# A change to a kernel

A Trainium2 kernel in raw Bass. Each change is traced through the code before it is run; then its result is given, and at the end why.

## The inputs

From the reference program:

~~~python
kernel_name = 'mk_dlrm_tower_d1_rec_r8_3c3762'
~~~

The reference program's inputs, by name, type and shape:

~~~text
r_dense_features: float32 [2048, 128]
ids: int32 [2048, 26]
tbl_0: float32 [125000, 128]
tbl_1: float32 [1250, 128]
tbl_2: float32 [1250, 128]
tbl_3: float32 [1250, 128]
tbl_4: float32 [1250, 128]
tbl_5: float32 [12500, 128]
tbl_6: float32 [1000, 128]
tbl_7: float32 [12500, 128]
tbl_8: float32 [1000, 128]
tbl_9: float32 [1250, 128]
tbl_10: float32 [1000, 128]
tbl_11: float32 [1000, 128]
tbl_12: float32 [12500, 128]
tbl_13: float32 [1250, 128]
tbl_14: float32 [12500, 128]
tbl_15: float32 [12500, 128]
tbl_16: float32 [12500, 128]
tbl_17: float32 [1000, 128]
tbl_18: float32 [1250, 128]
tbl_19: float32 [1000, 128]
tbl_20: float32 [12500, 128]
tbl_21: float32 [1000, 128]
tbl_22: float32 [12500, 128]
tbl_23: float32 [1250, 128]
tbl_24: float32 [1250, 128]
tbl_25: float32 [1000, 128]
W_top1: float32 [607, 512]
b_top1: float32 [512]
W_top2: float32 [512, 256]
b_top2: float32 [256]
W_top3: float32 [256, 1]
~~~

## The kernel

This version passes the check below.

~~~python
from contextlib import ExitStack
import concourse.bass as bass
from concourse import mybir
BATCH, TABLES, D = 2048, 26, 128
HALF, TILE, SPG = 256, 128, 4
JT = TILE // SPG
GPH = HALF // SPG
NHALF = BATCH // HALF
SLOTS = TABLES + 1
COLS = TABLES
ROWS = 32
PAIRS = TABLES * (TABLES + 1) // 2
FCH = 3
FK = PAIRS // FCH
H1, H2 = 512, 256
M1, M2 = H1 // 128, H2 // 128
HOT_ROWS = 1000
HOT_CH = 8
HOT_K = HOT_ROWS // HOT_CH
HOT = [6, 8, 10, 11, 17, 19, 21]
GATHERED = [t for t in range(TABLES) if t not in HOT]
ORDER = GATHERED + HOT
NG, NH = len(GATHERED), len(HOT)
TGROUPS = [list(range(a, min(a + 4, NG))) for a in range(0, NG, 4)]
GR = len(TGROUPS)
GB = JT // 4
UNITS = 2
HB = (NH + 1) // 2
RAW = 3
BACK, PAIR, LAYER1, LAYER2, LAYER3, USES = 0, 7, 9, 11, 12, 13
DRAINS = "vavavav" "vv" "aa" "a" "v"
def drained_before(i):
    return DRAINS[:i].count("v"), DRAINS[:i].count("a")
def width(c):
    return TABLES - c
def first_pair(c):
    return sum(width(i) for i in range(c))
def build(nc, ids_tiles, ids_hot, dense_t, tables, w1_dense, w1_pairs, b1, w2, b2, w3, y):
    fp32, f32r, i32 = mybir.dt.float32, mybir.dt.float32r, mybir.dt.int32
    ALU, ACT = mybir.AluOpType, mybir.ActivationFunctionType
    ctx = ExitStack()
    with ctx:
        def sb(name, shape, dt=fp32):
            return ctx.enter_context(nc.sbuf_tensor(name, shape, dt))
        def sem(name):
            return ctx.enter_context(nc.semaphore(name))
        ids_sb = sb("ids_sb", [128, 2 * NHALF + 2, TABLES], i32)
        index = sb("index", [128, 2, TABLES], i32)
        ids_cast = sb("ids_cast", [128, NH * HALF], i32)
        dense = sb("dense", [D, HALF])
        dense_hi, dense_lo = sb("dense_hi", [D, HALF], f32r), sb("dense_lo", [D, HALF], f32r)
        emb = sb("emb", [128, 2, NG * D])
        embT = sb("embT", [D, 2, JT, SPG, ROWS])
        onehot = sb("onehot", [128, UNITS, HOT_CH, HALF], f32r)
        hot_hi = sb("hot_hi", [HOT_K, NH, HOT_CH * D], f32r)
        hot_lo = sb("hot_lo", [HOT_K, NH, HOT_CH * D], f32r)
        row_id = sb("row_id", [128, HOT_CH])
        row_id_i = sb("row_id_i", [128, HOT_CH], i32)
        dots = sb("dots", [128, COLS, GPH])
        pairs_all = sb("pairs", [128, SPG, PAIRS])
        pairs = pairs_all[0:GPH, :, :]
        pairs_hi, pairs_lo = sb("pairs_hi", [FK, FCH, HALF], f32r), sb("pairs_lo", [FK, FCH, HALF], f32r)
        w1d_hi, w1d_lo = sb("w1d_hi", [128, H1], f32r), sb("w1d_lo", [128, H1], f32r)
        w1p_hi, w1p_lo = sb("w1p_hi", [FK, FCH * H1], f32r), sb("w1p_lo", [FK, FCH * H1], f32r)
        w2_hi, w2_lo = sb("w2_hi", [128, M1 * H2], f32r), sb("w2_lo", [128, M1 * H2], f32r)
        w3s = sb("w3s", [128, M2])
        b1s = sb("b1s", [128, M1])
        b2s = sb("b2s", [128, M2])
        h1 = sb("h1", [128, M1 * HALF])
        h1_hi, h1_lo = sb("h1_hi", [128, M1 * HALF], f32r), sb("h1_lo", [128, M1 * HALF], f32r)
        h2 = sb("h2", [128, M2, HALF])
        ys = sb("ys", [128, NHALF * 2])
        ident = sb("ident", [128, 128])
        scrap = sb("scrap", [1, 4])
        raw = [dots[:, :, :].rearrange("p c g -> p (c g)"), pairs_all[:, :, :].rearrange("p s f -> p (s f)"), h1]
        def bank(name):
            return ctx.enter_context(nc.psum_tensor(name, [128, 512], fp32))
        turn_ps = [bank(f"turn_ps{i}") for i in range(2)]
        hot_ps = [bank(f"hot_ps{i}") for i in range(2)]
        dots_ps = [bank(f"dots_ps{i}") for i in range(2)]
        misc_ps = [bank(f"misc_ps{i}") for i in range(2)]
        s_ids, s_out = sem("s_ids"), sem("s_out")
        s_consts = sem("s_consts")
        s_dense = sem("s_dense")
        s_cast = [sem(f"s_cast{i}") for i in range(2)]
        s_raw = [sem(f"s_raw{i}") for i in range(RAW)]
        s_fold = sem("s_fold")
        s_ident, s_rowid, s_rowid_f = sem("s_ident"), sem("s_rowid"), sem("s_rowid_f")
        split_hi, split_lo = sem("split_hi"), sem("split_lo")
        index_ready = [sem(f"index_ready{t}") for t in range(2)]
        gathered = [sem(f"gathered{t}") for t in range(2)]
        turn_full = sem("turn_full")
        turned = sem("turned")
        dense_in = sem("dense_in")
        dense_split_hi, dense_split = sem("dense_split_hi"), sem("dense_split")
        onehot_ready, hot_done = sem("onehot_ready"), sem("hot_done")
        hot_in = sem("hot_in")
        dots_full = sem("dots_full")
        dots_v, dots_a = sem("dots_v"), sem("dots_a")
        misc_full = sem("misc_full")
        misc_v, misc_a = sem("misc_v"), sem("misc_a")
        pairs_hi_ready = sem("pairs_hi_ready")
        h1_hi_ready, h1_ready = sem("h1_hi_ready"), sem("h1_ready")
        block = ctx.enter_context(nc.Block())
        def rows(slot, first, count):
            return embT[:, slot, :, :, first:first + count]
        def dots_part(t, b, s):
            at = t * JT + 4 * b
            return dots[32 * s:32 * s + 32, :, at:at + 4]
        def dots_bank(b, s):
            v = dots_ps[b % 2][32 * s:32 * s + 32, :].rearrange("p (g c) -> p c g", g=4)
            return v[:, s * 32:s * 32 + COLS, :]
        jobs = [(n % RAW, HOT_K, HOT_CH * D, hot_hi[:, n, :], hot_lo[:, n, :]) for n in range(NH)]
        jobs.append((2, 128, M1 * H2, w2_hi[:, :], w2_lo[:, :]))
        jobs.append((1, FK, 2 * H1, w1p_hi[:, 0:2 * H1], w1p_lo[:, 0:2 * H1]))
        jobs.append((2, FK, H1, w1p_hi[:, 2 * H1:3 * H1], w1p_lo[:, 2 * H1:3 * H1]))
        jobs.append((1, 128, H1, w1d_hi[:, :], w1d_lo[:, :]))
        NJ, FOLD = len(jobs), len(jobs) - 1
        def staged(eng, j):
            slot, parts, size = jobs[j][:3]
            eng.wait_ge(s_raw[slot], 16 * sum(job[0] == slot for job in jobs[:j + 1]))
            if j == FOLD:
                eng.wait_ge(s_fold, 1)
            return raw[slot][0:parts, 0:size]
        @block.sync
        def _(sp):
            def load_cast(part, half):
                a, b = (0, UNITS * HALF) if part == 0 else (UNITS * HALF, NH * HALF)
                src = ids_hot[bass.ds(half, 1), a:b]
                sp.dma_start(ids_cast[:, a:b], bass.AP(src.tensor, src.offset, [[0, 128], [1, b - a]]))\
                  .then_inc(s_cast[part], 16)
            def load_dense(half):
                sp.dma_start(dense[:, :], dense_t[bass.ds(half, 1), :, :].rearrange("a d n -> d (a n)"))\
                  .then_inc(s_dense, 16)
            sources = [tables[t].rearrange("(p c) d -> p (c d)", c=HOT_CH) for t in HOT]
            sources.append(w2.rearrange("(a p) n -> p a n", p=128))
            sources.append(w1_pairs[0:2 * FK, :].rearrange("(a p) n -> p a n", a=2))
            sources.append(w1_pairs[2 * FK:3 * FK, :])
            sources.append(w1_dense.rearrange("(a p) n -> p a n", a=2))
            def load_job(j):
                slot, parts, size = jobs[j][:3]
                before = [i for i in range(j) if jobs[i][0] == slot]
                if before:
                    sp.wait_ge(split_lo, before[-1] + 1)
                if j == NH:
                    sp.wait_ge(split_lo, NH)
                if j == FOLD:
                    size = 2 * H1
                out = raw[slot][0:parts, 0:size]
                if len(sources[j].shape) == 3:
                    out = out.rearrange("p (a n) -> p a n", a=sources[j].shape[1])
                sp.dma_start(out, sources[j]).then_inc(s_raw[slot], 16)
            sp.dma_start(ids_sb[:, 0:2 * NHALF, :], ids_tiles).then_inc(s_ids, 16)
            load_cast(0, 0)
            load_job(0)
            load_job(1)
            load_cast(1, 0)
            load_job(2)
            load_dense(0)
            sp.dma_start(w3s[:, :], w3).then_inc(s_consts, 16)
            sp.dma_start(b1s[:, :], b1).then_inc(s_consts, 16)
            sp.dma_start(b2s[:, :], b2).then_inc(s_consts, 16)
            for j in range(3, NH):
                load_job(j)
                if j == 3:
                    sp.wait_ge(onehot_ready, UNITS)
                    load_cast(0, 1)
            for j in range(NH, NJ):
                load_job(j)
            with sp.Fori(0, NHALF) as k:
                sp.wait_ge(onehot_ready, NH * (k + 1))
                load_cast(1, k + 1)
                sp.wait_ge(dense_split, k + 1)
                load_dense(k + 1)
                sp.wait_ge(onehot_ready, NH * (k + 1) + UNITS)
                load_cast(0, k + 2)
            sp.wait_ge(misc_v, DRAINS.count("v") * NHALF + 1)
            sp.dma_start(y, ys[:, :]).then_inc(s_out, 16)
            sp.wait_ge(s_out, 16)
            sp.wait_ge(s_cast[0], 16 * (NHALF + 2))
            sp.wait_ge(s_cast[1], 16 * (NHALF + 1))
            sp.wait_ge(s_dense, 16 * (NHALF + 1))
        @block.gpsimd
        def _(pool):
            pool.iota(row_id_i[:, :], [[1, HOT_CH]], base=0, channel_multiplier=HOT_CH).then_inc(s_rowid, 1)
            pool.memset(ident[:, :], 0.0).then_inc(s_ident, 1)
            pool.wait_ge(s_ident, 1)
            pool.affine_select(out=ident[:, :], in_=ident[:, :], compare_op=ALU.not_equal, fill=1.0,
                               base=0, pattern=[[-1, 128]], channel_multiplier=1).then_inc(s_ident, 1)
            with pool.Fori(0, NHALF) as k:
                for t in range(2):
                    pool.wait_ge(index_ready[t], k + 1)
                    pool.nop(nofuse=True)
                    for n, table in enumerate(GATHERED):
                        pool.indirect_dma_start(
                            emb[:, t, n * D:(n + 1) * D], None, tables[table],
                            bass.IndirectOffsetOnAxis(index[:, t, table:table + 1], 0)).then_inc(gathered[t], 16)
        @block.tensor
        def _(pe):
            def hot(k, n, first):
                b = n // 2
                if n % 2 == 0:
                    pe.wait_ge(hot_in, HB * k + b + 1)
                if first:
                    pe.wait_ge(split_lo, n + 1)
                pe.wait_ge(onehot_ready, NH * k + n + 1)
                out = hot_ps[b % 2][:, (n % 2) * HALF:(n % 2 + 1) * HALF]
                for c in range(HOT_CH):
                    for part in (hot_hi, hot_lo):
                        mm = nc.tensor.matmul(out, part[:, n, c * D:(c + 1) * D],
                                              onehot[0:HOT_K, n % UNITS, c, :],
                                              start=(c == 0 and part is hot_hi),
                                              stop=(c == HOT_CH - 1 and part is hot_lo))
                mm.then_inc(hot_done, 1)
            def turn(k, t, first, last):
                if first == 0:
                    pe.wait_ge(gathered[t], 16 * NG * (k + 1))
                for g, group in list(enumerate(TGROUPS))[first:last]:
                    u = t * GR + g
                    pe.wait_ge(turned, 2 * GR * k + u + 1)
                    for m, n in enumerate(group):
                        mm = nc.tensor.transpose(turn_ps[u % 2][:, m * 128:(m + 1) * 128],
                                                 emb[:, t, n * D:(n + 1) * D], ident[:, :])
                    mm.then_inc(turn_full, 1)
            def gram(k, t):
                pe.wait_ge(turned, 2 * GR * k + GR * (t + 1) + 2)
                pe.wait_ge(dense_in, k + 1)
                pe.wait_ge(hot_in, HB * (k + 1) + 2)
                for b in range(GB):
                    u = t * GB + b
                    pe.wait_ge(dots_v, 2 * GB * k + u + 1)
                    pe.wait_ge(dots_a, 2 * GB * k + u + 1)
                    for m in range(4):
                        group = embT[:, t, 4 * b + m, :, :]
                        out = dots_ps[b % 2][:, m * 128:(m + 1) * 128].rearrange("p (s c) -> p s c", s=SPG)
                        mm = nc.tensor.matmul(out[:, :, 0:COLS], group.rearrange("d s r -> d (s r)"),
                                              group[:, :, 0:COLS], start=True, stop=True)
                    mm.then_inc(dots_full, 1)
            def misc_bank(q, i):
                before = USES - 1 if i == 0 else USES - 2 if i == 1 else i - 2
                done = drained_before(before + 1)
                at = 1 if DRAINS[before] == "a" else 0
                n = DRAINS.count(DRAINS[before])
                pe.wait_ge((misc_v, misc_a)[at], n * q + (1 if i < 2 else done[at] + 1))
                return misc_ps[i % 2]
            def misc_drained(q, i):
                done = drained_before(i)
                pe.wait_ge(misc_v, DRAINS.count("v") * q + done[0] + 1)
                pe.wait_ge(misc_a, DRAINS.count("a") * q + done[1] + 1)
            def back(q, i):
                if i == 0:
                    pe.wait_ge(dots_v, 2 * GB * (q + 1) + 2)
                    pe.wait_ge(dots_a, 2 * GB * (q + 1) + 2)
                ps = misc_bank(q, BACK + i)
                pe.nop(nofuse=True)
                for m, c in enumerate(range(4 * i, min(4 * i + 4, COLS))):
                    mm = nc.tensor.transpose(ps[0:GPH, m * 128:(m + 1) * 128], dots[:, c, :], ident[:, :])
                mm.then_inc(misc_full, 1)
            def pair(q, i):
                if i == 0:
                    misc_drained(q, PAIR)
                ps = misc_bank(q, PAIR + i)
                pe.nop(nofuse=True)
                for f in range(2 * i, min(2 * i + 2, FCH)):
                    for s in range(SPG):
                        at = f % 2 * HALF + s * GPH
                        mm = nc.tensor.transpose(ps[0:FK, at:at + GPH], pairs[:, s, f * FK:(f + 1) * FK],
                                                 ident[0:GPH, 0:GPH])
                mm.then_inc(misc_full, 1)
            def split_product(out, chunks):
                terms = [term for w_hi, w_lo, x_hi, x_lo in chunks for term in ((w_hi, x_hi), (w_hi, x_lo), (w_lo, x_hi))]
                for n, (w, x) in enumerate(terms):
                    mm = nc.tensor.matmul(out, w, x, start=(n == 0), stop=(n == len(terms) - 1))
                return mm
            def layer1(q, i):
                if i == 0:
                    misc_drained(q, LAYER1)
                    pe.wait_ge(split_lo, NJ)
                    pe.wait_ge(dense_split, q + 1)
                ps = misc_bank(q, LAYER1 + i)
                for m in (2 * i, 2 * i + 1):
                    cols = slice(m * 128, (m + 1) * 128)
                    chunks = [(w1d_hi[:, cols], w1d_lo[:, cols], dense_hi[:, :], dense_lo[:, :])]
                    for f in range(FCH):
                        cols = slice(f * H1 + m * 128, f * H1 + (m + 1) * 128)
                        chunks.append((w1p_hi[:, cols], w1p_lo[:, cols], pairs_hi[:, f, :], pairs_lo[:, f, :]))
                    mm = split_product(ps[:, m % 2 * HALF:(m % 2 + 1) * HALF], chunks)
                mm.then_inc(misc_full, 1)
            def layer2(q, m):
                if m == 0:
                    pe.wait_ge(h1_ready, 2 * (q + 1))
                    misc_bank(q, LAYER2)
                ps = misc_ps[LAYER2 % 2]
                chunks = []
                for c in range(M1):
                    cols, x = slice(c * H2 + m * 128, c * H2 + (m + 1) * 128), slice(c * HALF, (c + 1) * HALF)
                    chunks.append((w2_hi[:, cols], w2_lo[:, cols], h1_hi[:, x], h1_lo[:, x]))
                mm = split_product(ps[:, m * HALF:(m + 1) * HALF], chunks)
                if m == M2 - 1:
                    mm.then_inc(misc_full, 1)
            def layer3(q):
                misc_drained(q, LAYER3)
                ps = misc_bank(q, LAYER3)
                for a in range(2):
                    for c in range(M2):
                        mm = nc.tensor.matmul(ps[:, a:a + 1], h2[:, c, a * 128:(a + 1) * 128], w3s[:, c:c + 1],
                                              start=(c == 0), stop=(c == M2 - 1))
                mm.then_inc(misc_full, 1)
            def half(k, first):
                q = None if first else k - 1
                for n in range(4):
                    hot(k, n, first)
                    if not first:
                        for i in range(2 * n, min(2 * n + 2, PAIR)):
                            back(q, i)
                turn(k, 0, 0, 2)
                hot(k, 4, first)
                turn(k, 0, 2, 4)
                if not first:
                    pair(q, 0)
                hot(k, 5, first)
                turn(k, 0, 4, GR)
                if not first:
                    pair(q, 1)
                if NH > 6:
                    hot(k, 6, first)
                if not first:
                    layer1(q, 0)
                if NH > 7:
                    hot(k, 7, first)
                if not first:
                    layer1(q, 1)
                gram(k, 0)
                turn(k, 1, 0, 2)
                if not first:
                    layer2(q, 0)
                turn(k, 1, 2, GR)
                if not first:
                    layer2(q, 1)
                gram(k, 1)
                if not first:
                    layer3(q)
            pe.wait_ge(s_ident, 2)
            half(0, True)
            pe.wait_ge(s_consts, 48)
            with pe.Fori(1, NHALF) as k:
                half(k, False)
            q = NHALF - 1
            for i in range(PAIR):
                back(q, i)
            for i in range(2):
                pair(q, i)
            for i in range(2):
                layer1(q, i)
            for m in range(M2):
                layer2(q, m)
            layer3(q)
        def misc_wait(eng, q, i):
            eng.wait_ge(misc_full, USES * q + i + 1)
        def back_out(eng, copy, q, i):
            misc_wait(eng, q, i)
            for m, c in enumerate(range(4 * i, min(4 * i + 4, COLS))):
                v = misc_ps[i % 2][0:GPH, m * 128:(m + 1) * 128].rearrange("g (s r) -> g s r", s=SPG)
                at = first_pair(c)
                last = copy(pairs[:, :, at:at + width(c)], v[:, :, c + 1:c + 1 + width(c)])
            last.then_inc(misc_v if DRAINS[i] == "v" else misc_a, 1)
        def pair_bank(i):
            w = (min(2 * i + 2, FCH) - 2 * i) * HALF
            return slice(2 * i * HALF, 2 * i * HALF + w), misc_ps[(PAIR + i) % 2][0:FK, 0:w]
        @block.scalar
        def _(act):
            def copy(out, in_):
                return nc.scalar.activation(out, in_, ACT.Copy)
            def split(j):
                data = staged(act, j)
                copy(jobs[j][3], data).then_inc(split_hi, 1)
            def hot_out(k, b):
                w = min(2, NH - 2 * b)
                act.wait_ge(hot_done, NH * k + 2 * b + w)
                for t in range(2):
                    v = hot_ps[b % 2][:, 0:w * HALF].rearrange("d (f t j s) -> d t j s f", f=w, t=2, j=JT)
                    out = copy(rows(t, 1 + NG + 2 * b, w), v[:, t])
                out.then_inc(hot_in, 1)
            def turn_out(k, t, first, last):
                for g, group in list(enumerate(TGROUPS))[first:last]:
                    u = t * GR + g
                    act.wait_ge(turn_full, 2 * GR * k + u + 1)
                    w = len(group)
                    v = turn_ps[u % 2][:, 0:w * 128].rearrange("d (f s j) -> d j s f", f=w, s=SPG)
                    copy(rows(t, 1 + group[0], w), v).then_inc(turned, 1)
            def dots_out(k, t, between={}):
                for b in range(GB):
                    if b in between:
                        between[b]()
                    act.wait_ge(dots_full, 2 * GB * k + t * GB + b + 1)
                    for s in (2, 3):
                        out = copy(dots_part(t, b, s), dots_bank(b, s))
                    out.then_inc(dots_a, 1)
            def pair_hi(q, i):
                misc_wait(act, q, PAIR + i)
                at, ps = pair_bank(i)
                copy(pairs_hi[:, :, :].rearrange("p f n -> p (f n)")[:, at], ps).then_inc(pairs_hi_ready, 1)
            def layer1_out(q, i):
                misc_wait(act, q, LAYER1 + i)
                for m in (2 * i, 2 * i + 1):
                    out = nc.scalar.activation(h1[:, m * HALF:(m + 1) * HALF],
                                               misc_ps[(LAYER1 + i) % 2][:, m % 2 * HALF:(m % 2 + 1) * HALF],
                                               ACT.Relu, bias=b1s[:, m:m + 1])
                out.then_inc(misc_a, 1)
            def layer1_hi(q, i):
                act.wait_ge(misc_a, DRAINS.count("a") * q + drained_before(LAYER1 + i + 1)[1] + 1)
                part = slice(2 * i * HALF, (2 * i + 2) * HALF)
                copy(h1_hi[:, part], h1[:, part]).then_inc(h1_hi_ready, 1)
            def layer2_out(q):
                misc_wait(act, q, LAYER2)
                for m in range(M2):
                    out = nc.scalar.activation(h2[:, m, :], misc_ps[LAYER2 % 2][:, m * HALF:(m + 1) * HALF],
                                               ACT.Relu, bias=b2s[:, m:m + 1])
                out.then_inc(misc_a, 1)
            def dense_hi_out(k):
                act.wait_ge(s_dense, 16 * (k + 1))
                copy(dense_hi[:, :], dense[:, :]).then_inc(dense_split_hi, 1)
            def half(k, first):
                q = None if first else k - 1
                for n in range(4):
                    if n % 2:
                        hot_out(k, n // 2)
                    if not first and 2 * n + 1 < PAIR:
                        back_out(act, copy, q, 2 * n + 1)
                turn_out(k, 0, 0, 4)
                if not first:
                    pair_hi(q, 0)
                turn_out(k, 0, 4, GR)
                hot_out(k, 2)
                if not first:
                    pair_hi(q, 1)
                if NH == 7:
                    hot_out(k, 3)
                if not first:
                    layer1_out(q, 0)
                    layer1_hi(q, 0)
                if NH == 8:
                    hot_out(k, 3)
                if not first:
                    layer1_out(q, 1)
                if first:
                    act.wait_ge(split_lo, NH)
                dots_out(k, 0, {1: lambda: first or layer1_hi(q, 1), 2: lambda: dense_hi_out(k)})
                if first:
                    for j in range(NH, NJ):
                        split(j)
                turn_out(k, 1, 0, GR)
                if not first:
                    layer2_out(q)
                dots_out(k, 1)
            for j in range(NH):
                split(j)
            act.wait_ge(s_consts, 48)
            half(0, True)
            with act.Fori(1, NHALF) as k:
                half(k, False)
            q = NHALF - 1
            for i in range(1, PAIR, 2):
                back_out(act, copy, q, i)
            for i in range(2):
                pair_hi(q, i)
            for i in range(2):
                layer1_out(q, i)
                layer1_hi(q, i)
            layer2_out(q)
        @block.vector
        def _(dve):
            def copy(out, in_):
                return nc.vector.tensor_copy(out, in_)
            def rest(out, full, high):
                return nc.vector.tensor_tensor(out, full, high, ALU.subtract)
            def split(j):
                data = staged(dve, j)
                dve.wait_ge(split_hi, j + 1)
                rest(jobs[j][4], data, jobs[j][3]).then_inc(split_lo, 1)
            def stage(t, tile):
                copy(index[:, t, :], ids_sb[:, bass.ds(tile, 1), :].rearrange("p a f -> p (a f)"))\
                    .then_inc(index_ready[t], 1)
            def stage_next(k, t):
                dve.wait_ge(turn_full, 2 * GR * k + GR * (t + 1))
                stage(t, 2 * k + t + 2)
            def one_hot(n, chunks=range(HOT_CH)):
                ids = ids_cast[0:HOT_K, n * HALF:(n + 1) * HALF]
                for c in chunks:
                    out = nc.vector.tensor_scalar(onehot[0:HOT_K, n % UNITS, c, :], ids, row_id[0:HOT_K, c:c + 1], None,
                                                  ALU.is_equal)
                if c == HOT_CH - 1:
                    out.then_inc(onehot_ready, 1)
            def one_hot_again(k, n):
                dve.wait_ge(hot_done, NH * k + n - UNITS + 1)
                one_hot(n)
            def dense_rows(k):
                dve.wait_ge(s_dense, 16 * (k + 1))
                for t in range(2):
                    v = dense[:, :].rearrange("d (s t j) -> d t j s", s=SPG, t=2)
                    out = copy(rows(t, 0, 1).rearrange("d j s r -> d j (s r)"), v[:, t])
                out.then_inc(dense_in, 1)
            def dots_out(k, t, ahead=False, between=None):
                for b in range(GB):
                    if between and b == 2:
                        between()
                    dve.wait_ge(dots_full, 2 * GB * k + t * GB + b + 1)
                    for s in (0, 1):
                        out = copy(dots_part(t, b, s), dots_bank(b, s))
                    out.then_inc(dots_v, 1)
                    if ahead:
                        if b == 0:
                            dve.wait_ge(hot_done, NH * (k + 1))
                        step = UNITS * HOT_CH // GB
                        one_hot(b * step // HOT_CH, range(b * step % HOT_CH, b * step % HOT_CH + step))
            def pair_lo(q, i):
                dve.wait_ge(pairs_hi_ready, 2 * q + i + 1)
                at, ps = pair_bank(i)
                rest(pairs_lo[:, :, :].rearrange("p f n -> p (f n)")[:, at], ps,
                     pairs_hi[:, :, :].rearrange("p f n -> p (f n)")[:, at]).then_inc(misc_v, 1)
            def h1_lo_out(q, i):
                dve.wait_ge(h1_hi_ready, 2 * q + i + 1)
                part = slice(2 * i * HALF, (2 * i + 2) * HALF)
                rest(h1_lo[:, part], h1[:, part], h1_hi[:, part]).then_inc(h1_ready, 1)
            def result(q):
                misc_wait(dve, q, LAYER3)
                copy(ys[:, bass.ds(2 * q, 2)], misc_ps[LAYER3 % 2][:, 0:2]).then_inc(misc_v, 1)
            def half(k, first):
                q = None if first else k - 1
                dense_rows(k)
                for n in range(2, 6):
                    if first:
                        split(n)
                    else:
                        back_out(dve, copy, q, 2 * n - 4)
                    one_hot_again(k, n)
                for n in (6, 7):
                    if first and n < NH:
                        split(n)
                    if n == 6 and n < NH:
                        one_hot_again(k, n)
                    if not first:
                        pair_lo(q, n - 6)
                    if n == 6:
                        stage_next(k, 0)
                    elif n < NH:
                        one_hot_again(k, n)
                if not first:
                    h1_lo_out(q, 0)
                dve.wait_ge(s_cast[0], 16 * (k + 2))
                def low_parts():
                    if not first:
                        h1_lo_out(q, 1)
                    dve.wait_ge(dense_split_hi, k + 1)
                    rest(dense_lo[:, :], dense[:, :], dense_hi[:, :]).then_inc(dense_split, 1)
                dots_out(k, 0, between=low_parts)
                if first:
                    for j in range(NH, NJ):
                        if j == FOLD:
                            dve.wait_ge(s_raw[jobs[j][0]], 16 * sum(job[0] == jobs[j][0] for job in jobs))
                            v = raw[jobs[j][0]]
                            nc.vector.tensor_tensor(v[:, 0:H1], v[:, 0:H1], v[:, H1:2 * H1], ALU.add).then_inc(s_fold, 1)
                        split(j)
                stage_next(k, 1)
                dots_out(k, 1, ahead=True)
                if not first:
                    result(q)
            nc.vector.memset(rows(0, SLOTS, ROWS - SLOTS), 0.0).then_inc(turned, 2)
            nc.vector.memset(rows(1, SLOTS, ROWS - SLOTS), 0.0).then_inc(hot_in, 2)
            nc.vector.memset(ids_sb[:, 2 * NHALF:, :], 0).then_inc(dots_v, 2)
            nc.vector.memset(scrap[:, 0:1], 0.0).then_inc(dots_a, 2)
            nc.vector.memset(scrap[:, 1:2], 0.0).then_inc(misc_v, 1)
            nc.vector.memset(scrap[:, 2:3], 0.0).then_inc(misc_a, 1)
            dve.wait_ge(s_ids, 16)
            for t in range(2):
                stage(t, t)
            dve.wait_ge(s_rowid, 1)
            copy(row_id[:, :], row_id_i[:, :]).then_inc(s_rowid_f, 1)
            dve.wait_ge(s_rowid_f, 1)
            dve.wait_ge(s_cast[0], 16)
            for n in range(UNITS):
                one_hot(n)
                split(n)
            dve.wait_ge(s_cast[1], 16)
            half(0, True)
            with dve.Fori(1, NHALF) as k:
                dve.wait_ge(s_cast[1], 16 * (k + 1))
                half(k, False)
            q = NHALF - 1
            for i in range(0, PAIR, 2):
                back_out(dve, copy, q, i)
            for i in range(2):
                pair_lo(q, i)
            for i in range(2):
                h1_lo_out(q, i)
            result(q)
def kernel(**inputs):
    import numpy as _np
    import concourse.bacc as _bacc
    from concourse import mybir as _mybir
    from concourse.bass_utils import run_bass_kernel_spmd as _run
    a = {name: _np.asarray(v) for name, v in inputs.items()}
    perm = []
    for c in range(COLS):
        for r in range(c + 1, SLOTS):
            if c == 0:
                perm.append(D + ORDER[r - 1])
            else:
                f, g = sorted((ORDER[c - 1], ORDER[r - 1]))
                perm.append(D + TABLES + f * (TABLES - 1) - f * (f - 1) // 2 + g - f - 1)
    w1 = a["W_top1"]
    ids = a["ids"].reshape(NHALF // 2, SPG, 2, 2, JT, TABLES)
    ids_tiles = ids.transpose(1, 4, 0, 2, 3, 5).reshape(TILE, 2 * NHALF, TABLES)
    ids_hot = ids[..., HOT].transpose(0, 2, 5, 3, 4, 1).reshape(NHALF, NH * HALF)
    dense = a["r_dense_features"].reshape(NHALF // 2, SPG, 2, GPH, D).transpose(0, 2, 4, 1, 3).reshape(NHALF, D, HALF)
    arrays = {
        "ids_tiles": ids_tiles,
        "ids_hot": _np.concatenate([ids_hot, ids_hot[:2]]),
        "dense_t": _np.concatenate([dense, dense[:1]]),
        "w1_dense": _np.concatenate([w1[:D], w1[-D:]]),
        "w1_pairs": w1[perm],
        "b1": a["b_top1"].reshape(-1, 128).T,
        "w2": a["W_top2"],
        "b2": a["b_top2"].reshape(-1, 128).T,
        "w3": a["W_top3"].reshape(-1, 128).T,
    }
    arrays.update({f"tbl_{t}": a[f"tbl_{t}"] for t in range(TABLES)})
    nc = _bacc.Bacc("TRN2", target_bir_lowering=False, num_devices=1)
    h = {}
    for name in arrays:
        arrays[name] = _np.ascontiguousarray(arrays[name])
        h[name] = nc.dram_tensor(name, arrays[name].shape, _mybir.dt.from_np(arrays[name].dtype), kind="ExternalInput").ap()
    y = nc.dram_tensor("y", (128, NHALF * 2), _mybir.dt.float32, kind="ExternalOutput").ap()
    build(nc, h["ids_tiles"], h["ids_hot"], h["dense_t"], [h[f"tbl_{t}"] for t in range(TABLES)], h["w1_dense"],
          h["w1_pairs"], h["b1"], h["w2"], h["b2"], h["w3"], y)
    r = _run(nc, [arrays], core_ids=[0])
    out = r.results[0]["y"].reshape(2, GPH, NHALF // 2, 2, 2)
    return _np.ascontiguousarray(out.transpose(2, 4, 0, 3, 1)).reshape(BATCH, 1)
~~~

## The check

Each version is built for the chip and then run in the instruction-level simulator with its race detector on. The run must end, and the outputs must be finite and agree with the reference within bounds. A version can fail by a data race, a semaphore race, a deadlock, NaN or inf, wrong values, a read of memory that it has not written, or a refusal by the build. The simulator fills memory that was never written with NaN and refuses most reads of bytes that still belong to an earlier tile.

## Change 1, to the kernel above

~~~diff
--- before.py
+++ after.py
@@ -10,8 +10,12 @@
 COLS = TABLES
 ROWS = 32
 PAIRS = TABLES * (TABLES + 1) // 2
+CPAIRS = COLS // 2
+MERGED = sum(TABLES - 1 - c for c in range(0, COLS, 2))
+REST = MERGED - 128
+POS = 128 + 64
 FCH = 3
-FK = PAIRS // FCH
+FK = [128, 128, 64 + REST]
 H1, H2 = 512, 256
 M1, M2 = H1 // 128, H2 // 128
 HOT_ROWS = 1000
@@ -27,14 +31,14 @@
 UNITS = 2
 HB = (NH + 1) // 2
 RAW = 3
-BACK, PAIR, LAYER1, LAYER2, LAYER3, USES = 0, 7, 9, 11, 12, 13
-DRAINS = "vavavav" "vv" "aa" "a" "v"
+BACK, PAIR, LAYER1, LAYER2, LAYER3, USES = 0, 4, 6, 8, 9, 10
+DRAINS = "vava" "vv" "aa" "a" "v"
 def drained_before(i):
     return DRAINS[:i].count("v"), DRAINS[:i].count("a")
-def width(c):
-    return TABLES - c
-def first_pair(c):
-    return sum(width(i) for i in range(c))
+def width(cp):
+    return TABLES - 1 - 2 * cp
+def first_merged(cp):
+    return sum(width(i) for i in range(cp))
 def build(nc, ids_tiles, ids_hot, dense_t, tables, w1_dense, w1_pairs, b1, w2, b2, w3, y):
     fp32, f32r, i32 = mybir.dt.float32, mybir.dt.float32r, mybir.dt.int32
     ALU, ACT = mybir.AluOpType, mybir.ActivationFunctionType
@@ -57,11 +61,11 @@
         row_id = sb("row_id", [128, HOT_CH])
         row_id_i = sb("row_id_i", [128, HOT_CH], i32)
         dots = sb("dots", [128, COLS, GPH])
-        pairs_all = sb("pairs", [128, SPG, PAIRS])
-        pairs = pairs_all[0:GPH, :, :]
-        pairs_hi, pairs_lo = sb("pairs_hi", [FK, FCH, HALF], f32r), sb("pairs_lo", [FK, FCH, HALF], f32r)
+        pairs_all = sb("pairs_all", [128, HOT_CH * D])
+        pairs = pairs_all[:, 0:SPG * POS].rearrange("p (s f) -> p s f", s=SPG)
+        pairs_hi, pairs_lo = sb("pairs_hi", [128, FCH, HALF], f32r), sb("pairs_lo", [128, FCH, HALF], f32r)
         w1d_hi, w1d_lo = sb("w1d_hi", [128, H1], f32r), sb("w1d_lo", [128, H1], f32r)
-        w1p_hi, w1p_lo = sb("w1p_hi", [FK, FCH * H1], f32r), sb("w1p_lo", [FK, FCH * H1], f32r)
+        w1p_hi, w1p_lo = sb("w1p_hi", [128, FCH * H1], f32r), sb("w1p_lo", [128, FCH * H1], f32r)
         w2_hi, w2_lo = sb("w2_hi", [128, M1 * H2], f32r), sb("w2_lo", [128, M1 * H2], f32r)
         w3s = sb("w3s", [128, M2])
         b1s = sb("b1s", [128, M1])
@@ -72,7 +76,7 @@
         ys = sb("ys", [128, NHALF * 2])
         ident = sb("ident", [128, 128])
         scrap = sb("scrap", [1, 4])
-        raw = [dots[:, :, :].rearrange("p c g -> p (c g)"), pairs_all[:, :, :].rearrange("p s f -> p (s f)"), h1]
+        raw = [dots[:, :, :].rearrange("p c g -> p (c g)"), pairs_all, h1]
         def bank(name):
             return ctx.enter_context(nc.psum_tensor(name, [128, 512], fp32))
         turn_ps = [bank(f"turn_ps{i}") for i in range(2)]
@@ -112,8 +116,8 @@
             return v[:, s * 32:s * 32 + COLS, :]
         jobs = [(n % RAW, HOT_K, HOT_CH * D, hot_hi[:, n, :], hot_lo[:, n, :]) for n in range(NH)]
         jobs.append((2, 128, M1 * H2, w2_hi[:, :], w2_lo[:, :]))
-        jobs.append((1, FK, 2 * H1, w1p_hi[:, 0:2 * H1], w1p_lo[:, 0:2 * H1]))
-        jobs.append((2, FK, H1, w1p_hi[:, 2 * H1:3 * H1], w1p_lo[:, 2 * H1:3 * H1]))
+        jobs.append((1, 128, 2 * H1, w1p_hi[:, 0:2 * H1], w1p_lo[:, 0:2 * H1]))
+        jobs.append((2, FK[2], H1, w1p_hi[0:FK[2], 2 * H1:3 * H1], w1p_lo[0:FK[2], 2 * H1:3 * H1]))
         jobs.append((1, 128, H1, w1d_hi[:, :], w1d_lo[:, :]))
         NJ, FOLD = len(jobs), len(jobs) - 1
         def staged(eng, j):
@@ -134,8 +138,8 @@
                   .then_inc(s_dense, 16)
             sources = [tables[t].rearrange("(p c) d -> p (c d)", c=HOT_CH) for t in HOT]
             sources.append(w2.rearrange("(a p) n -> p a n", p=128))
-            sources.append(w1_pairs[0:2 * FK, :].rearrange("(a p) n -> p a n", a=2))
-            sources.append(w1_pairs[2 * FK:3 * FK, :])
+            sources.append(w1_pairs[0:256, :].rearrange("(a p) n -> p a n", a=2))
+            sources.append(w1_pairs[256:, :])
             sources.append(w1_dense.rearrange("(a p) n -> p a n", a=2))
             def load_job(j):
                 slot, parts, size = jobs[j][:3]
@@ -237,7 +241,7 @@
                                               group[:, :, 0:COLS], start=True, stop=True)
                     mm.then_inc(dots_full, 1)
             def misc_bank(q, i):
-                before = USES - 1 if i == 0 else USES - 2 if i == 1 else i - 2
+                before = (i - 2) % USES
                 done = drained_before(before + 1)
                 at = 1 if DRAINS[before] == "a" else 0
                 n = DRAINS.count(DRAINS[before])
@@ -253,19 +257,22 @@
                     pe.wait_ge(dots_a, 2 * GB * (q + 1) + 2)
                 ps = misc_bank(q, BACK + i)
                 pe.nop(nofuse=True)
-                for m, c in enumerate(range(4 * i, min(4 * i + 4, COLS))):
-                    mm = nc.tensor.transpose(ps[0:GPH, m * 128:(m + 1) * 128], dots[:, c, :], ident[:, :])
+                for m, cp in enumerate(range(4 * i, min(4 * i + 4, CPAIRS))):
+                    mm = nc.tensor.transpose(ps[:, m * 128:(m + 1) * 128],
+                                             dots[:, 2 * cp:2 * cp + 2, :].rearrange("p c g -> p (c g)"), ident[:, :])
                 mm.then_inc(misc_full, 1)
             def pair(q, i):
                 if i == 0:
                     misc_drained(q, PAIR)
                 ps = misc_bank(q, PAIR + i)
                 pe.nop(nofuse=True)
-                for f in range(2 * i, min(2 * i + 2, FCH)):
-                    for s in range(SPG):
-                        at = f % 2 * HALF + s * GPH
-                        mm = nc.tensor.transpose(ps[0:FK, at:at + GPH], pairs[:, s, f * FK:(f + 1) * FK],
-                                                 ident[0:GPH, 0:GPH])
+                for s in range(SPG):
+                    if i == 0:
+                        mm = nc.tensor.transpose(ps[:, s * 128:(s + 1) * 128], pairs[:, s, 0:128], ident[:, :])
+                    else:
+                        at = slice(s * GPH, (s + 1) * GPH)
+                        nc.tensor.transpose(ps[0:FK[2], at], pairs[64:128, s, 64:MERGED], ident[64:128, 64:128])
+                        mm = nc.tensor.transpose(ps[0:64, at], pairs[0:64, s, 128:POS], ident[0:64, 0:64])
                 mm.then_inc(misc_full, 1)
             def split_product(out, chunks):
                 terms = [term for w_hi, w_lo, x_hi, x_lo in chunks for term in ((w_hi, x_hi), (w_hi, x_lo), (w_lo, x_hi))]
@@ -283,7 +290,8 @@
                     chunks = [(w1d_hi[:, cols], w1d_lo[:, cols], dense_hi[:, :], dense_lo[:, :])]
                     for f in range(FCH):
                         cols = slice(f * H1 + m * 128, f * H1 + (m + 1) * 128)
-                        chunks.append((w1p_hi[:, cols], w1p_lo[:, cols], pairs_hi[:, f, :], pairs_lo[:, f, :]))
+                        chunks.append((w1p_hi[0:FK[f], cols], w1p_lo[0:FK[f], cols],
+                                       pairs_hi[0:FK[f], f, :], pairs_lo[0:FK[f], f, :]))
                     mm = split_product(ps[:, m % 2 * HALF:(m % 2 + 1) * HALF], chunks)
                 mm.then_inc(misc_full, 1)
             def layer2(q, m):
@@ -311,8 +319,7 @@
                 for n in range(4):
                     hot(k, n, first)
                     if not first:
-                        for i in range(2 * n, min(2 * n + 2, PAIR)):
-                            back(q, i)
+                        back(q, n)
                 turn(k, 0, 0, 2)
                 hot(k, 4, first)
                 turn(k, 0, 2, 4)
@@ -359,14 +366,22 @@
             eng.wait_ge(misc_full, USES * q + i + 1)
         def back_out(eng, copy, q, i):
             misc_wait(eng, q, i)
-            for m, c in enumerate(range(4 * i, min(4 * i + 4, COLS))):
-                v = misc_ps[i % 2][0:GPH, m * 128:(m + 1) * 128].rearrange("g (s r) -> g s r", s=SPG)
-                at = first_pair(c)
-                last = copy(pairs[:, :, at:at + width(c)], v[:, :, c + 1:c + 1 + width(c)])
-            last.then_inc(misc_v if DRAINS[i] == "v" else misc_a, 1)
+            ps = misc_ps[i % 2]
+            cps = range(4 * i, min(4 * i + 4, CPAIRS))
+            for m, cp in enumerate(cps):
+                v = ps[:, m * 128:(m + 1) * 128].rearrange("g (s r) -> g s r", s=SPG)
+                at = first_merged(cp)
+                copy(pairs[:, :, at:at + width(cp)], v[:, :, 2 * cp + 2:2 * cp + 2 + width(cp)])
+            v = ps[0:GPH, 8 * i + 1:8 * i + 2]
+            at = MERGED + 4 * i
+            v = bass.AP(v.tensor, v.offset, [v.ap[0], [ROWS, SPG], [128 + 2, len(cps)]])
+            copy(pairs[0:GPH, :, at:at + len(cps)], v).then_inc(misc_v if DRAINS[i] == "v" else misc_a, 1)
         def pair_bank(i):
-            w = (min(2 * i + 2, FCH) - 2 * i) * HALF
-            return slice(2 * i * HALF, 2 * i * HALF + w), misc_ps[(PAIR + i) % 2][0:FK, 0:w]
+            ps = misc_ps[(PAIR + i) % 2]
+            if i == 0:
+                return (ps[:, :].rearrange("p (s f g) -> p f s g", s=SPG, f=2),
+                        *(x[:, 0:2, :].rearrange("p f (s g) -> p f s g", s=SPG) for x in (pairs_hi, pairs_lo)))
+            return ps[0:FK[2], 0:HALF], pairs_hi[0:FK[2], 2, :], pairs_lo[0:FK[2], 2, :]
         @block.scalar
         def _(act):
             def copy(out, in_):
@@ -398,8 +413,8 @@
                     out.then_inc(dots_a, 1)
             def pair_hi(q, i):
                 misc_wait(act, q, PAIR + i)
-                at, ps = pair_bank(i)
-                copy(pairs_hi[:, :, :].rearrange("p f n -> p (f n)")[:, at], ps).then_inc(pairs_hi_ready, 1)
+                ps, high, low = pair_bank(i)
+                copy(high, ps).then_inc(pairs_hi_ready, 1)
             def layer1_out(q, i):
                 misc_wait(act, q, LAYER1 + i)
                 for m in (2 * i, 2 * i + 1):
@@ -425,8 +440,8 @@
                 for n in range(4):
                     if n % 2:
                         hot_out(k, n // 2)
-                    if not first and 2 * n + 1 < PAIR:
-                        back_out(act, copy, q, 2 * n + 1)
+                    if not first and n % 2:
+                        back_out(act, copy, q, n)
                 turn_out(k, 0, 0, 4)
                 if not first:
                     pair_hi(q, 0)
@@ -515,9 +530,8 @@
                         one_hot(b * step // HOT_CH, range(b * step % HOT_CH, b * step % HOT_CH + step))
             def pair_lo(q, i):
                 dve.wait_ge(pairs_hi_ready, 2 * q + i + 1)
-                at, ps = pair_bank(i)
-                rest(pairs_lo[:, :, :].rearrange("p f n -> p (f n)")[:, at], ps,
-                     pairs_hi[:, :, :].rearrange("p f n -> p (f n)")[:, at]).then_inc(misc_v, 1)
+                ps, high, low = pair_bank(i)
+                rest(low, ps, high).then_inc(misc_v, 1)
             def h1_lo_out(q, i):
                 dve.wait_ge(h1_hi_ready, 2 * q + i + 1)
                 part = slice(2 * i * HALF, (2 * i + 2) * HALF)
@@ -531,8 +545,8 @@
                 for n in range(2, 6):
                     if first:
                         split(n)
-                    else:
-                        back_out(dve, copy, q, 2 * n - 4)
+                    elif n in (2, 4):
+                        back_out(dve, copy, q, n - 2)
                     one_hot_again(k, n)
                 for n in (6, 7):
                     if first and n < NH:
@@ -561,6 +575,8 @@
                             v = raw[jobs[j][0]]
                             nc.vector.tensor_tensor(v[:, 0:H1], v[:, 0:H1], v[:, H1:2 * H1], ALU.add).then_inc(s_fold, 1)
                         split(j)
+                    dve.wait_ge(split_lo, NJ)
+                    nc.vector.memset(pairs[0:GPH, :, MERGED + CPAIRS:POS], 0.0)
                 stage_next(k, 1)
                 dots_out(k, 1, ahead=True)
                 if not first:
@@ -600,15 +616,20 @@
     from concourse import mybir as _mybir
     from concourse.bass_utils import run_bass_kernel_spmd as _run
     a = {name: _np.asarray(v) for name, v in inputs.items()}
-    perm = []
-    for c in range(COLS):
-        for r in range(c + 1, SLOTS):
+    w1 = a["W_top1"]
+    def weight_rows(found):
+        rows = []
+        for c, r in found:
             if c == 0:
-                perm.append(D + ORDER[r - 1])
+                rows.append(D + ORDER[r - 1])
             else:
                 f, g = sorted((ORDER[c - 1], ORDER[r - 1]))
-                perm.append(D + TABLES + f * (TABLES - 1) - f * (f - 1) // 2 + g - f - 1)
-    w1 = a["W_top1"]
+                rows.append(D + TABLES + f * (TABLES - 1) - f * (f - 1) // 2 + g - f - 1)
+        return w1[rows]
+    even, odd = ([(c + side, r) for c in range(0, COLS, 2) for r in range(c + 2, SLOTS)] for side in (0, 1))
+    even += [(c, c + 1) for c in range(0, COLS, 2)]
+    w1_pairs = [weight_rows(even[:128]), weight_rows(odd[:128]), weight_rows(even[128:]),
+                _np.zeros((POS - len(even), H1), w1.dtype), weight_rows(odd[128:])]
     ids = a["ids"].reshape(NHALF // 2, SPG, 2, 2, JT, TABLES)
     ids_tiles = ids.transpose(1, 4, 0, 2, 3, 5).reshape(TILE, 2 * NHALF, TABLES)
     ids_hot = ids[..., HOT].transpose(0, 2, 5, 3, 4, 1).reshape(NHALF, NH * HALF)
@@ -618,7 +639,7 @@
         "ids_hot": _np.concatenate([ids_hot, ids_hot[:2]]),
         "dense_t": _np.concatenate([dense, dense[:1]]),
         "w1_dense": _np.concatenate([w1[:D], w1[-D:]]),
-        "w1_pairs": w1[perm],
+        "w1_pairs": _np.concatenate(w1_pairs),
         "b1": a["b_top1"].reshape(-1, 128).T,
         "w2": a["W_top2"],
         "b2": a["b_top2"].reshape(-1, 128).T,
~~~

### Trace

1. Hunks in order.
   - Constants: CPAIRS=13, MERGED=25+23+...+1=169, REST=41, POS=192, FK=[128,128,105].
   - USES falls from 13 to 10 and DRAINS becomes "vavavvaaav"; `width` and `first_merged` now go by column pair.
   - Buffers: `pairs_all` is [128,1024] with `pairs` as a view of 4x192; `pairs_hi/lo` and `w1p_hi/lo` take 128 partitions; `raw[1]` is `pairs_all`.
   - Jobs 8 and 9 and their sources change shape.
   - `misc_bank` uses `(i - 2) % USES`.
   - `back` transposes two columns at once. `pair` splits into a full transpose (i=0) and two half-array ones (i=1).
   - `layer1` slices by FK[f]. The PE, ACT and DVE schedules go to four back uses.
   - `back_out` gains a hand-built AP, and `pair_bank` returns three views.
   - DVE gains a wait and a memset of pairs columns 182:192.
   - The host reorders the `w1_pairs` rows.

2. Counts. Is every pair held once? Even columns give 169 + 13 adjacent pairs = 182, odd columns give 169, total 351 = 26*27/2. Host rows are 128 + 128 + 54 + 10 + 41 = 361, so `w1_pairs[256:, :]` has 105 rows = FK[2], and job 9's `raw[2][0:105, 0:512]` matches. Job 8 is 128 x 1024, exactly the width of `pairs_all`. Job 10 loads 1024 columns too.

3. `back`. `dots[:, 2*cp:2*cp+2, :]` is [128,128], so output partition = side*64+g and column = s*32+r. Four cps fill 512 columns, one bank; i=3 holds cp=12 only. The copy takes r from 2cp+2 for 25-2cp entries, ending at 26. For cp=0 that is 2..26 (25 entries); for cp=12 it is r=26 alone. For the odd column 2cp+1, r starts at c+1, so nothing is lost there; the even column lacks only r=2cp+1.

4. The missing pair comes through `[v.ap[0], [ROWS, SPG], [128 + 2, len(cps)]]` from offset 8i+1. The address is m*128 + s*32 + 2(4i+m)+1 = 8i+1+130m+32s, as written. The maximum at i=2 is 17+390+96=503, below 512; i=3 has one entry, up to 121. Partition step stays in dim 0. The destination is 169+4i onward, i=3 writing column 181. This agrees with the host's `even += [(c, c + 1) ...]`.

5. `pair(q,0)`: `pairs[:, s, 0:128]` becomes [feature, side*64+g] at columns s*128. The view `"p (s f g) -> p f s g"` makes f=0 even and f=1 odd, matching `even[:128]`, `odd[:128]`. The destination column is s*64+g, the order of `dense`. DVE's `rest` now has three free dims. Is that legal? The Trainium skill gives tensor_tensor three 3-D patterns, with partitions carried by a separate channel count, so three free dims fit. Only one tensor input is in PSUM.

6. `pair(q,1)`: odd side reads partitions 64:128, columns 64:169, giving 105 output rows; rows 64..104 are odd 128:169. Rows 0..63 then get overwritten by the even side's 128:192. Rows 0..40 are even rest, 41..53 adjacent pairs, 54..63 zeros, which the host order repeats. Identity bases match the inputs (64 and 0), and `ident[64:128,64:128]` is an identity.

7. Are those two transposes a bank conflict? They use row groups starting at 64 and at 0, and write overlapping parts of one bank with no wait between. The Trainium skill says different row tiles may not access one bank at the same time, and reports the error for different row tiles "of one tiling mode"; it also says matmuls start and complete in program order, so the overwrite order holds. The first has 105 output columns (a 128-column tile) and the second 64, so neighbours alternate in shape: 64x128 at row 64, then 64x64 at row 0, then back. By that reading no two neighbours share a tiling mode. Whether the check flags this is not settled by the printed lines; it stays as the main risk.

8. Unwritten reads. Columns 0:169 are written on all 128 partitions by 13 copies, 169:182 on partitions 0:64, and 182:192 by `memset(pairs[0:GPH, :, MERGED + CPAIRS:POS], 0.0)`. The odd side reads nothing above 169. `pairs_hi` chunk 2 and w1p chunk 2 are written and read only on 0:105.

9. Is the memset ordered after the staged use of `raw[1]`? `dve.wait_ge(split_lo, NJ)` covers DVE's own reads; each split waited on `split_hi`, covering ACT; the DMA is covered by `s_raw`. Afterwards only columns below 182 are rewritten. PE's reader waits through `misc_drained(q, PAIR)` on later DVE increments, and ScalarE and VectorE queues are strict FIFO. The back copies likewise put one increment on the last copy of a batch.

10. Semaphores. v drains: back 0, back 2, two pair_lo, result = 5. a drains: back 1, back 3, two layer1, layer2 = 5. Bank parity: USES=10 is even, so use 0 follows use 8 on bank 0 and use 1 follows use 9 on bank 1; `(i-2)%10` gives 8 ('a') and 9 ('v'), waiting 5q+1. For i=2, v 5q+2; LAYER1 waits v 5q+5, a 5q+3; LAYER2 waits a 5q+4; LAYER3 waits v 5q+5, a 5q+6. Each is the count through the drain that it needs. `layer1_hi` waits a 5q+4 and 5q+5, correct.

11. Could the new interleaving lock? PE: hot0, back0, hot1, back1, hot2, back2, hot3, back3. DVE: back_out0, one_hot 2 (after hot 0), one_hot 3 (after hot 1), back_out2, one_hot 4. back2 needs back_out0 and hot2 needs one_hot 2, both earlier on DVE. ACT: hot_out0, back_out1, hot_out1, back_out3; back3 needs back_out1, which precedes. No cycle. The middle trip k=4 shifts the misc_v and misc_a counts by 5 and misc_full by 10; the tail repeats i=0..3 over both engines.

12. Reuse. back_out(q+1) writes `pairs` after misc_full that follows PE's pair(q). pair_hi(q+1) likewise follows layer1(q). Next dots writes wait for gram, issued after back(q). SBUF falls by 380 fp32 per partition.

13. Weighing: indices, weights, counts and waits all agree. The riskiest new access is the pair of half-array transposes into one bank; program-order completion and the alternating tile shapes close it in part. Forecast: the version passes, with a PSUM conflict as the main alternative.

Verdict before the run: it passes the check (chance of passing: 66 in 100).

### Result

The version failed with a data race.

~~~text
PsumBankConflict: PSUM bank conflict (core 0): PE WRITE(misc_ps1) and the earlier PE WRITE(misc_ps1) both use PSUM bank 7, partitions 0-31, and nothing orders them: the earlier instruction is PE instruction #347 and engine PE is only synchronized with PE instructions through #319. PSUM collision: two Tensor Engine matmuls from different row tiles (stationary operands at SBUF partitions 64 and 0, tiling mode 64x128) write the same PSUM bank quadrant (partitions 0-104 and 0-63) without ordering. The PE array runs different row tiles of one tiling mode concurrently; on trn2 this is NRT error 1004 (PSUM_COLLISION) at 4 or more fp32 columns per matmul and silently wrong sums at 1-2 columns.
Prior Instruction I-763 :  PE Matmult out=[dt.float32@misc_ps1_set:[[512, 105], [1, 64]]] in=[dt.float32@ident_set+8256:[[128, 64], [1, 64]], dt.float32@pairs_all_set+65600:[[1024, 64], [1, 105]]] start_tensor_calc=True stop_tensor_calc=True is_transpose=True tile_size=(64, 128) tile_position=(64, 0) 
Current Instruction I-764 :  PE Matmult out=[dt.float32@misc_ps1_set:[[512, 64], [1, 64]]] in=[dt.float32@ident_set:[[128, 64], [1, 64]], dt.float32@pairs_all_set+128:[[1024, 64], [1, 64]]] start_tensor_calc=True stop_tensor_calc=True is_transpose=True tile_size=(64, 64) tile_position=(0, 0) 
~~~

## Trying a fix

Steps 7 and 13 of the trace found this fault. The message gives I-763 a stationary operand at partition 64 and I-764 one at partition 0, in tiling mode 64x128, writing partitions 0-104 and 0-63 of misc_ps1, bank 7. The alternating column widths do not make them two modes.

~~~diff
--- before.py
+++ after.py
@@ -272,6 +272,8 @@
                     else:
                         at = slice(s * GPH, (s + 1) * GPH)
-                        nc.tensor.transpose(ps[0:FK[2], at], pairs[64:128, s, 64:MERGED], ident[64:128, 64:128])
-                        mm = nc.tensor.transpose(ps[0:64, at], pairs[0:64, s, 128:POS], ident[0:64, 0:64])
+                        nc.tensor.matmul(ps[0:FK[2], at], pairs[:, s, 64:MERGED], ident[:, 64:128],
+                                         start=True, stop=True)
+                        mm = nc.tensor.matmul(ps[0:64, at], pairs[:, s, 128:POS], ident[:, 0:64],
+                                              start=True, stop=True)
                 mm.then_inc(misc_full, 1)
             def split_product(out, chunks):
@@ -577,5 +579,5 @@
                         split(j)
                     dve.wait_ge(split_lo, NJ)
-                    nc.vector.memset(pairs[0:GPH, :, MERGED + CPAIRS:POS], 0.0)
+                    nc.vector.memset(pairs[:, :, MERGED:POS], 0.0)
                 stage_next(k, 1)
                 dots_out(k, 1, ahead=True)
~~~

Both products now contract over all 128 partitions, so each uses the one full-height row tile and queue order keeps the overwrite. Columns 64:128 and 0:64 of `ident` select the odd and even side. The unselected side is multiplied by zero, so it must be finite: the wider memset covers columns 169:192. Its overlap with later back copies is ordered through dots_v and misc_full. No count changes. Remaining risks are a flaw the first fault hid, and fp32 matmul rounding. Chance of passing: 85 in 100.

The patched version passed the check.

The pass confirms that with both operands starting at partition 0 over all 128 partitions the conflict is gone; it was not run on a chip. This cures the fault and adds no wait. It gives up the half-array tiles, and in `pair(q, 1)` transposes for fp32 matmuls. The wider `memset` was not tested alone: job 10, loaded over job 8, had already left finite data there. No other printed place mixes row tiles. The message names mode 64x128 for the pair, though its instruction lines give `tile_size=(64, 128)` and `tile_size=(64, 64)`.

## Why change 1 failed

The deciding rule stands in the message and in the Trainium skill's PSUM page: different row tiles of one tiling mode may not write one PSUM bank quadrant at the same time, and software must order them. Before the change, every transpose in `pair` read `pairs` from partition 0 with `ident[0:GPH, 0:GPH]`, so there was one row tile.

A chip may be harmed: the measured error 1004 is for tiles of one tiling mode, and the message puts this pair in one, 64x128.

The trace in hindsight. Step 7 went wrong. It found the exact pair and the rule and kept the pair as the main risk, but argued it down: "program order, so the overwrite order holds" and "By that reading no two neighbours share a tiling mode". Order of completion does not stop two row tiles from writing one bank while both are in flight. The phrase "of one tiling mode" describes what was measured. The message puts both transposes in one mode, 64x128, so the differing shapes were counted toward safety without support.

Step 13 repeats the error by calling the risk closed "in part" while forecasting a pass. The patched version needed no change to the layout or the semaphore counts of steps 2 to 6, 10 and 12.

To carry over. When matmuls or transposes are split over partition ranges, check whether operands starting at different row tiles write one PSUM bank quadrant without a wait. Neither queue order nor a difference in tile shape that leaves them in one tiling mode orders them.
